# A change to a kernel

A Trainium2 kernel in raw Bass for eight cores. Each change is traced through the code before it is run; then its result is given, and at the end why.

## The inputs

From the reference program:

~~~python
kernel_name = 'mk_early_fusion_d1_tok_img1024_r4_94bd29'
~~~

The reference program's inputs, by name, type and shape, before any split over the cores:

~~~text
x: float32 [32, 3, 96, 96]
txt: float32 [32, 32, 256]
L0_tok_W: float32 [256, 768]
L0_tok_b: float32 [256]
L0_tok_pos_embd: float32 [1, 36, 256]
L0_attn_Wqkv: float32 [768, 256]
L0_attn_Wg: float32 [16, 256]
L0_attn_bg: float32 [16]
L0_attn_Wb: float32 [16, 256]
L0_attn_bb: float32 [16]
L0_attn_Wout: float32 [256, 256]
L0_ffn_router_w: float32 [256, 8]
L0_ffn_w1: float32 [8, 256, 256]
L0_ffn_w2: float32 [8, 256, 256]
L0_ffn_shared_gate_up: float32 [256, 512]
L0_ffn_shared_down: float32 [256, 256]
L0_ffn_shared_gate_w: float32 [256, 1]
~~~

## The kernel

This version passes the check below. Parts that the changes do not touch are left out, as marked.

~~~python
from contextlib import ExitStack
import concourse.bass as bass
from concourse import mybir
F32 = mybir.dt.float32
I32 = mybir.dt.int32
U32 = mybir.dt.uint32
ALU = mybir.AluOpType
ACT = mybir.ActivationFunctionType
AX = mybir.AxisListType
P = 128
CORES = 8
B_ALL = 32
B = B_ALL // CORES
D = 256
KD = D // P
H, DH = 16, 16
PATCHES, TXT = 36, 32
T = PATCHES + TXT
PD = 768
KP = PD // P
E = 8
F = 256
EPS_LN = 1e-5
EPS_N2 = 1e-24
STEPS = (PATCHES, TXT)
TILES = len(STEPS)
TOK = tuple(B * s for s in STEPS)
TOK_MAX = max(TOK)
PARTS = tuple(-(-t // P) for t in TOK)
DIMS = DH // KD
SUB = tuple(t // n for t, n in zip(TOK, PARTS))
C = 4
HALVES = 2
ROWS = DH // HALVES
LANES = B * H
assert HALVES * LANES == P
QUAD = H * HALVES
QUADS = P // QUAD
TURNS = ROWS // QUADS
CHUNKS = tuple(s // C for s in STEPS)
CHUNK0 = (0, CHUNKS[0])
KK = C * (C - 1) // 2
QK = C * (C + 1) // 2
MAGIC = 0x5F3759DF
NEWTON, ROOT_STEPS = 2 + 3 * 3, 1 + 3
KEYS_END, QUERIES_END = (NEWTON, NEWTON + ROOT_STEPS), (NEWTON + ROOT_STEPS,) * TILES
RSTD_BANK, GATE_BANK, PAIR_BANK, QK_BANK = (4, 6), (7, 7), (0, 0), (5, 7)
PAIRS_AT = (0, CHUNKS[0] * KK)
NORMS_AT = ((0, STEPS[0]), (2 * STEPS[0], 2 * STEPS[0] + STEPS[1]))
NORMS = 2 * sum(STEPS)
FIRST_NORMS = STEPS[0]
NORM_BANK = (6, 4)
LOGITS_BANK = (7, 0)
C_BIAS, C_POS = 0, KD
C_HEADS = C_POS + KD * PATCHES
C_IDENT = C_HEADS + QUAD
C_IOTA = C_IDENT + P
C_GATE = C_IOTA + E
CONSTS = C_GATE + 2
PIECES = 3
PIECE = KP // PIECES
UNITS = E + 2
UP_BANKS = 3
SUMS_AT = (9,)
FIRST_DOWN = (5, 0, 6, 1, 7, 2, 3, 4, E)
DOWN_BEFORE = 7
LATE_SUMS_BEHIND = 2
EARLY = (2, 4)
LAST_UP = (0, 1, 2, 3, 4, E, E + 1, 5, 6, 7)
# ... lines 70 to 75 stand in the diff
CELL_BANK = {(0, 0): 6, (0, 1): 1, (0, 2): 2, (1, 0): 5, (1, 1): 7}
CELL_GROUPS = tuple(CELL_BANK)
CELL_MOST = 512 // (2 * C * DH)
CELLS_AT = {(0, 2): (0, 1), (0, 5): (0, 2), (0, 8): (1, 0)}
LANE_DIMS = (((0, 6), (6, DIMS)), ((0, DIMS),))
LANES_DONE = tuple(sum(len(p) for p in LANE_DIMS[:i + 1]) for i in range(TILES))
KEY_BANK, QUERY_BANK, VALUE_BANK = ((1, 2), (3,)), ((1, 2), (1,)), 3
def group_no(i, grp):
    return sum(len(g) for g in GROUPS[:i]) + grp
def cell_end(i, grp):
    a, b = GROUPS[i][grp]
    return min(b, a + CELL_MOST)
def largest_group(solves):
    return max(GROUPS[i][grp][1] - GROUPS[i][grp][0] for i, grp in solves)
def group_of(i, c):
    return next(n for n, (a, b) in enumerate(GROUPS[i]) if a <= c < b)
SUMS = (((0, 4), (4, 7)), ((0, 3), (3, 6)))
HALVED = SUMS[1][-1][1]
SUM_END = tuple(g[-1][1] for g in SUMS)
SUM0 = (0, len(SUMS[0]))
READS = 2
OLAST0 = (0, CHUNKS[0] - SUM_END[0])
WARM_PIECE, WARM_MEAN = (9, 2, 3), 2
WARM_OUT, WARM_TURN, WARM_NORM = 10, 3, 5
POOL_AHEAD = 1
LANES_PLAN = (0, 3, 2, 0, 0, 0, 0, 0, 0)
PREPARE_PLAN = (1, 3, 3, 2, 2, 2, 1, 0, 3)
POOL_PLAN = (5, 1, 3, 1, 2, 2, 2, 0)
FILL_FROM = 3
POOL_CLEARED = 1 + 2 * TILES
POOL_WEIGHTS = 5
WEIGHTS_AT = ((4, 1), (5, 1), (6, 1))
OUTPUTS_AT = {}
def fused_block(nc, patches, txt, consts, w_patch, w_qkvg, w_out, w_router, w_up, w_down, w_shared_up,
                w_shared_down, outs):
    with ExitStack() as ctx:
        def sb(name, shape, dt=F32):
            return ctx.enter_context(nc.sbuf_tensor(name, shape, dt))
        def per_tile(name, shape_of, dt=F32):
            return [sb(f"{name}{i}", shape_of(i), dt) for i in range(TILES)]
        def sem(name):
            return ctx.enter_context(nc.semaphore(name))
        cst = sb("cst", [P, CONSTS])
        patch_room = sb("patch_room", [P, KP * (D + TOK[0])])
        wp = patch_room[:, 0:KP * D].rearrange("p (k d) -> p k d", k=KP)
        xin = patch_room[:, KP * D:].rearrange("p (k t) -> p k t", k=KP)
        wq_room = sb("wq_room", [P, KD * (3 * D + 2 * QUAD)])
        wq = wq_room[:].rearrange("p (k d) -> p k d", k=KD)
        wo = sb("wo", [P, TURNS, D])
        wo_mean = sb("wo_mean", [P, TURNS])
        wr = sb("wr", [P, KD, E + 1])
        wu = sb("wu", [P, E, KD, F])
        wd = sb("wd", [P, E, KD, D])
        wsu = sb("wsu", [P, KD, 2 * F])
        wsd = sb("wsd", [P, KD, D])
        mean_w = sb("mean_w", [P, P])
        half_gate = sb("half_gate", [P, 2])
        minus_half = sb("minus_half", [P, max(PARTS)])
        ident = cst[:, C_IDENT:C_IDENT + P]
        heads_of = cst[:, C_HEADS:C_IDENT]
        dims_of = sb("dims_of", [P, DIMS, QUAD])
        h = per_tile("h", lambda i: [P, KD, TOK[i]])
        h1 = per_tile("h1", lambda i: [P, KD, TOK[i]])
# ... lines 139 to 148 left out
        q_s, k_s, q_sq, k_sq = ([heads(n, i) for i in range(TILES)] for n in range(4))
        v_s = [heads(4, i, "p (k b t) -> p k b t") for i in range(TILES)]
# ... lines 151 to 159 left out
        key_norms = [inv[:, NORMS_AT[i][0]:NORMS_AT[i][0] + STEPS[i]] for i in range(TILES)]
        query_norms = [inv[:, NORMS_AT[i][1]:NORMS_AT[i][1] + STEPS[i]] for i in range(TILES)]
# ... lines 162 to 174 left out
        S = sb("S", [P, sum(CHUNKS), ROWS, DH])
# ... lines 176 to 201 left out
        comb = per_tile("comb", lambda i: [SUB[i], PARTS[i], E + 1])
        cb = wq_room[:, 0:(E + 1) * TOK[0]].rearrange("p (t e) -> p e t", e=E + 1)
        hs = [room[:, 0:(E + 1) * KD * TOK[i]].rearrange("p (e k t) -> p e k t", e=E + 1, k=KD)
              for i, room in enumerate((heads_room, patch_room))]
        hprod = per_tile("hprod", lambda i: [P, KD, TOK[i]])
        out_s = [sb("out_s0", [P, KD, TOK[0]]), sb("out_s1", [TOK[1], D])]
        comb_d = nc.dram_tensor("comb_d", [TOK[0], E + 1], F32).ap()
        bank = [ctx.enter_context(nc.psum_tensor(f"bank{n}", [P, 512], F32)) for n in range(8)]
# ... lines 210 to 242 left out
        out_stored = [sem(f"out_stored{i}") for i in range(TILES)]
        (pe_patch, pe_mean, pe_var, pe_rstd, pe_k, pe_q, pe_gate, pe_v, pe_klanes, pe_vlanes, pe_qlanes, pe_n2, pe_kk, pe_qk, pe_lane_rstd, pe_sums, pe_turned, pe_wout,
         pe_router, pe_up, pe_down, pe_last_down, pe_h1) = (
            sem(n) for n in ("pe_patch", "pe_mean", "pe_var", "pe_rstd", "pe_k", "pe_q", "pe_gate", "pe_v", "pe_klanes", "pe_vlanes",
                             "pe_qlanes", "pe_n2",
                             "pe_kk", "pe_qk", "pe_lane_rstd", "pe_sums", "pe_turned", "pe_wout", "pe_router", "pe_up", "pe_down",
                             "pe_last_down", "pe_h1"))
# ... lines 250 to 259 left out
        (dve_const, dve_h, dve_xc, dve_vare, dve_x2, dve_kkp, dve_n2, dve_z, dve_newton, dve_beta, dve_gi, dve_bgi,
         dve_first, dve_A, dve_xk, dve_solve, dve_X, dve_PQ, dve_prod, dve_w, dve_terms, dve_S, dve_o,
         dve_h1, dve_lg, dve_z9, dve_route, dve_comb, dve_hprod, dve_hw, dve_out, dve_scaled, dve_acc) = (
            sem(n) for n in ("dve_const", "dve_h", "dve_xc", "dve_vare", "dve_x2", "dve_kkp", "dve_n2", "dve_z",
                             "dve_newton", "dve_beta", "dve_gi", "dve_bgi", "dve_first", "dve_A", "dve_xk", "dve_solve",
                             "dve_X", "dve_PQ", "dve_prod", "dve_w", "dve_terms", "dve_S", "dve_o",
                             "dve_h1", "dve_lg", "dve_z9", "dve_route", "dve_comb", "dve_hprod", "dve_hw",
                             "dve_out", "dve_scaled", "dve_acc"))
        block = ctx.enter_context(nc.Block())
        def norm_no(phase, i):
            return phase * TILES + i
        def solves(eng, i, grp, at, counted, keys_done, product_done, done, room, pairs=None):
            a, b = GROUPS[i][grp]
            def keys():
                eng.wait_ge(k_in, LANES_DONE[i])
                eng.wait_ge(dve_first, i + 1)
                eng.tensor_tensor(X[i][:, a:b, :, ROWS:], kin[i].rearrange("p j (n c) -> p n c j", c=C)[:, a:b],
                                  first_k[i][:, a:b].unsqueeze(3).to_broadcast([P, b - a, C, DH]), ALU.mult)\
                   .then_inc(keys_done, 1)
            def product(s):
                left = C - 1 - s
                if s == 0:
                    eng.wait_ge(dve_A, (i + 1) * (C - 1))
                    eng.wait_ge(keys_done, at + 1)
                    eng.wait_ge(pool_xv, group_no(i, grp) + 1)
                    if pairs is not None:
                        eng.wait_ge(act_pairs, C - 1)
                if at or s:
                    eng.wait_ge(done, counted * (C - 1) + s)
                shape = [P, b - a, left, ROWS + DH]
                eng.tensor_tensor(room[:, 0:b - a, 0:left], X[i][:, a:b, s:s + 1].to_broadcast(shape),
                                  (A[i] if pairs is None else pairs)[:, a:b, s + 1:C, s].unsqueeze(3).to_broadcast(shape), ALU.mult)\
                   .then_inc(product_done, 1)
            def subtract(s):
                left = C - 1 - s
                eng.wait_ge(product_done, counted * (C - 1) + s + 1)
                eng.tensor_tensor(X[i][:, a:b, s + 1:C], X[i][:, a:b, s + 1:C], room[:, 0:b - a, 0:left],
                                  ALU.subtract).then_inc(done, 1)
            return [keys] + [part for s in range(C - 1) for part in (lambda s=s: product(s), lambda s=s: subtract(s))]
        def key_products(eng, i, done):
            eng.wait_ge(act_k, i + 1)
            k = k_s[i].rearrange("p b k (n c) -> p (b k) n c", c=C)
            out = kk_prod[i][:].rearrange("p b k n s -> p (b k) n s")
            for c in range(1, C):
                at = c * (c - 1) // 2
                eng.tensor_tensor(out[:, :, :, at:at + c],
                                  k[:, :, :, c:c + 1].to_broadcast([P, B * KD, CHUNKS[i], c]), k[:, :, :, 0:c],
                                  ALU.mult).then_inc(done, 1)
        @block.sync
        def _(sp):
            for n in range(PIECES):
                at = slice(n * PIECE, (n + 1) * PIECE)
                sp.dma_start(xin[:, at], patches[:, at]).then_inc(ld_patch[n], 16)
            sp.dma_start(wp[:, KP - 1:], w_patch[:, KP - 1:]).then_inc(ld_wpatch[PIECES - 1], 16)
            sp.dma_start(h[1][:], txt).then_inc(ld_txt, 16)
            sp.dma_start(wq[:, :, D:2 * D], w_qkvg[:, :, D:2 * D]).then_inc(ld_wk, 16)
            sp.wait_ge(pe_qk, TILES)
            sp.dma_start(wo[:], w_out).then_inc(ld_out, 16)
            sp.dma_start(wr[:], w_router).then_inc(ld_router, 16)
            sp.dma_start(wu[:], w_up).then_inc(ld_up, 16)
            sp.dma_start(wsu[:], w_shared_up).then_inc(ld_shared, 16)
            sp.dma_start(wsd[:], w_shared_down).then_inc(ld_shared, 16)
            sp.dma_start(wd[:], w_down).then_inc(ld_down, 16)
            sp.wait_ge(dve_comb, 1)
            sp.dma_start(comb_d.rearrange("(n s) e -> s n e", n=PARTS[0]), comb[0][:]).then_inc(comb_stored, 16)
            sp.wait_ge(pe_v, TILES)
# ... lines 326 to 339 stand in the diff
                for n, (l, r) in enumerate(pairs):
                    mm = pe.matmul(dst, l, r, start=(n == 0), stop=(n == len(pairs) - 1))
                if done is not None:
                    mm.then_inc(done, 1)
            def means(i):
                if i == 0:
                    pe.wait_ge(dve_h, 1)
                else:
                    pe.wait_ge(ld_txt, 16)
                matmuls(stats(0, i)[:, 0:TOK[i]], [(mean_w[:], h[i][:, d, :]) for d in range(KD)], pe_mean)
            def attended_means(i):
                matmuls(bank[4][:, 0:TOK[i]],
                        [(mean_w[:], h[i][:, d, :]) for d in range(KD)]
                        + [(wo_mean[:, n:n + 1].to_broadcast([P, P]), o_heads[i][:, n]) for n in range(TURNS)], pe_mean)
            def variances(phase, i):
                n, s = norm_no(phase, i), SUB[i]
                pe.wait_ge(act_sq, n + 1)
                for part in range(PARTS[i]):
                    matmuls(stats(phase, i)[0:s, VAR + part:VAR + part + 1],
                            [(sq[i][:, d, part * s:(part + 1) * s], mean_w[:, 0:1]) for d in range(KD)],
                            pe_var if part == PARTS[i] - 1 else None)
            def deviations(i):
                s = SUB[i]
                pe.wait_ge(pool_rstd, norm_no(1, i) + 1)
                for part in range(PARTS[i]):
                    matmuls(stats(1, i)[:, RSTD + part * s:RSTD + (part + 1) * s],
                            [(rstd[i][:, part:part + 1].to_broadcast([s, P]), ident[0:s, 0:s])],
                            pe_rstd if part == PARTS[i] - 1 else None)
            def by_lane(dst, pairs_of, done):
                for b in range(B):
                    matmuls(dst[b * QUAD:(b + 1) * QUAD], pairs_of(b), done if b == B - 1 else None)
            def lane_deviations(i):
                t, s = STEPS[i], SUB[i]
                def of(col):
                    def pairs(b):
                        part, first = divmod(b * t, s)
                        return [(col[:, part:part + 1].to_broadcast([s, QUAD]), ident[0:s, first:first + t])]
                    return pairs
                if i == 1:
                    pe.wait_ge(dve_n2, 1)
                pe.wait_ge(dve_vare, i + 1)
                by_lane(bank[RSTD_BANK[i]][:, t:2 * t], of(vare[i]), None)
                pe.wait_ge(pool_rstd, i + 1)
                by_lane(bank[RSTD_BANK[i]][:, 0:t], of(rstd[i]), pe_lane_rstd)
            def project(i, m, blk):
                t, first = TOK[i], m * D + blk * P
                if i == 0 and m == 0 and blk == 0:
                    pe.wait_ge(k_in, 1)
                if i >= 1 and blk == 0:
                    pe.wait_ge((act_qsq, act_ksq, v_in)[m], i)
                    if m == 1:
                        pe.wait_ge(k_in, LANES_DONE[0])
                if i == 0 and blk == 0:
                    pe.wait_ge((ld_wq, ld_wk, ld_wvg)[m], 16)
                matmuls(bank[1 + m][:, blk * t:(blk + 1) * t],
                        [(wq[:, d, first:first + P], xc[i][:, d, :]) for d in range(KD)],
                        (pe_q, pe_k, pe_v)[m] if blk == KD - 1 else None)
            def gates(i):
                t = STEPS[i]
                if i == 0:
                    pe.wait_ge(ld_wvg, 16)
                else:
                    pe.wait_ge(dve_z, 1)
                for m in range(2):
                    first = 3 * D + m * QUAD
# ... lines 405 to 409 left out
            def key_lanes(i, part):
# ... lines 411 to 415 left out
                else:
                    pe.wait_ge(act_k, TILES)
                    pe.wait_ge(v_in, TILES)
                dims_by_lane(i, part, KEY_BANK, k_s[i], pe_klanes)
            def query_lanes(i, part):
                if i == 0 and part == 0:
                    pe.wait_ge(act_qsq, TILES)
                elif i == 0:
                    pe.wait_ge(act_ksq, TILES)
                else:
                    pe.wait_ge(act_q, TILES)
# ... lines 427 to 458 left out
            def query_products(i):
                pe.wait_ge(pool_qkp, (i + 1) * C)
                if i == 0:
                    pe.wait_ge(dve_vare, TILES)
                else:
                    pe.wait_ge(dve_z, TILES)
# ... lines 465 to 509 left out
            def up(i, u, dst, x):
# ... lines 511 to 515 left out
                for f in range(KD):
                    cols = slice(f * P, (f + 1) * P)
                    shared = slice((u - E) * F + f * P, (u - E) * F + (f + 1) * P)
                    matmuls(dst[:, f * t:(f + 1) * t],
                            [(wu[:, u, d, cols] if u < E else wsu[:, d, shared], x[:, d, :]) for d in range(KD)],
                            pe_up if f == KD - 1 else None)
            def first_up(u):
                if u < UP_BANKS:
                    pe.wait_ge(dve_terms, CHUNKS[0])
                    pe.wait_ge((q_in, q_in, k_in)[u], LANES_DONE[1])
                else:
                    old = u - UP_BANKS
                    if old < EARLY[0]:
                        pe.wait_ge(dve_scaled, old + 1)
                    else:
                        pe.wait_ge(act_hs, old + 1)
                if u < EARLY[0]:
                    pe.wait_ge(dve_xc, norm_no(1, 0) + 1)
                else:
                    pe.wait_ge(dve_x2, 1)
                up(0, u, bank[1 + u % UP_BANKS], xc[0] if u < EARLY[0] else x2[0])
            def down(n):
                e, t = FIRST_DOWN[n], TOK[0]
                if n == 0:
                    pe.wait_ge(ld_down, 16)
                    pe.wait_ge(dve_PQ, TILES * C)
                    pe.wait_ge(dve_terms, CHUNKS[0] + cell_end(1, 0))
                if e < POOL_WEIGHTS:
                    pe.wait_ge(pool_hw, e + 1)
                else:
                    pe.wait_ge(dve_hw, e - POOL_WEIGHTS + 1)
                for blk in range(KD):
                    cols = slice(blk * P, (blk + 1) * P)
                    for f in range(KD):
                        mm = pe.matmul(bank[5 + blk][:, 0:t], wd[:, e, f, cols] if e < E else wsd[:, f, cols],
                                       hs[0][:, e, f, :], start=(n == 0 and f == 0), stop=(n == E and f == KD - 1))
                if n == E:
                    mm.then_inc(pe_down, 1)
            def last_up(n):
                u = LAST_UP[n]
                if n < len(LAST_BANKS):
                    if LAST_BANKS[n] == 4:
                        pe.wait_ge(dve_h1, TILES)
                    if n == 0:
                        pe.wait_ge(act_hs, E + 1)
                        pe.wait_ge(dve_hprod, 1)
                else:
                    old = LAST_UP[n - len(LAST_BANKS)]
                    if old < EARLY[1]:
                        pe.wait_ge(dve_scaled, EARLY[0] + old + 1)
                    elif old == E + 1:
                        pe.wait_ge(dve_hprod, TILES)
                    else:
                        pe.wait_ge(act_hs, E + 2 + LAST_HIDDEN.index(old))
                if u < EARLY[1]:
                    pe.wait_ge(dve_xc, norm_no(1, 1) + 1)
                else:
                    pe.wait_ge(dve_x2, TILES)
                up(1, u, bank[LAST_BANKS[n % len(LAST_BANKS)]], xc[1] if u < EARLY[1] else x2[1])
            def last_down(n):
                e = LAST_DOWN[n]
                if n < 2:
                    pe.wait_ge(dve_out, 1)
                else:
                    pe.wait_ge(dve_acc, n - 1)
                if e == E:
# ... lines 582 to 590 stand in the diff
                tr.then_inc(pe_h1, 1)
            def warm(n):
                for _ in range(n):
                    pe.matmul(bank[3][:, 0:P], mean_w[:], mean_w[:], start=True, stop=True)
            pe.wait_ge(dve_const, 1)
            for n in range(PIECES):
                warm(WARM_PIECE[n])
                pe.wait_ge(ld_patch[n], 16)
                pe.wait_ge(ld_wpatch[n], 32 if n == PIECES - 1 else 16)
                for blk in range(KD):
                    for k in range(n * PIECE, (n + 1) * PIECE):
                        mm = pe.matmul(bank[(7, 6)[blk]][:, 0:TOK[0]], wp[:, k, blk * P:(blk + 1) * P], xin[:, k, :],
                                       start=(k == 0), stop=(k == KP - 1))
                    if n == PIECES - 1:
                        mm.then_inc(pe_patch, 1)
            warm(WARM_MEAN)
            means(0)
            means(1)
            pe.wait_ge(dve_xc, 1)
            project(0, 1, 0)
            variances(0, 0)
            project(0, 1, 1)
            gates(0)
            lane_deviations(0)
            first_key_norms()
            variances(0, 1)
            key_lanes(0, 0)
            key_lanes(0, 1)
            for blk in range(KD):
                project(0, 2, blk)
            key_products(0)
            value_lanes(0)
            gates(1)
            lane_deviations(1)
            for blk in range(KD):
                project(0, 0, blk)
            for blk in range(KD):
                project(1, 1, blk)
            other_norms(0, 1)
            for blk in range(KD):
                project(1, 2, blk)
            for blk in range(KD):
                project(1, 0, blk)
            other_norms(1, 0)
            other_norms(1, 1, pe_n2)
            key_products(1)
            value_lanes(1)
            query_products(0)
            query_lanes(0, 0)
            query_lanes(0, 1)
            key_lanes(1, 0)
            query_products(1)
            query_lanes(1, 0)
            pe.wait_ge(dve_PQ, C)
            output_sums(0, 0)
            pe.wait_ge(k_in, LANES_DONE[1])
            output_sums(0, 1)
            warm(WARM_OUT)
            heads_turned(0)
            warm(WARM_TURN)
            attention_out(0)
            attended_means(0)
            warm(WARM_NORM)
            variances(1, 0)
# ... lines 655 to 690 left out
        def _(act):
            act.preload_act_table_set("silu_and_others")
            for n in range(PIECES):
                at = slice(n * PIECE, min((n + 1) * PIECE, KP - 1))
                act.dma_start(wp[:, at], w_patch[:, at]).then_inc(ld_wpatch[n], 16)
            act.dma_start(cst[:], consts).then_inc(ld_const, 16)
            act.dma_start(wq[:, :, 2 * D:], w_qkvg[:, :, 2 * D:]).then_inc(ld_wvg, 16)
            act.dma_start(wq[:, :, 0:D], w_qkvg[:, :, 0:D]).then_inc(ld_wq, 16)
# ... lines 699 to 730 left out
            def lanes(dst, i, part, banks, ready, done):
                act.wait_ge(ready, (i and LANES_DONE[i - 1]) + part + 1)
                by_dim = dst[i][:].rearrange("p (k j) t -> p k j t", k=KD)
                act.activation(by_dim[:, :, slice(*LANE_DIMS[i][part])], lane_block(banks[i][part], i, part), ACT.Copy)\
# ... lines 735 to 770 left out
            def cells(i, grp):
                a, b = GROUPS[i][grp][0], cell_end(i, grp)
                keys, ends = cell_operands(i, grp)
                if (i, grp) == (0, 0):
                    act.wait_ge(act_guard, TILES)
# ... lines 776 to 794 left out
            def pairs():
                act.wait_ge(dve_A, TILES * (C - 1))
                for s in range(C - 1):
                    act.activation(pairs_kept[:, :, s + 1:C, s], A[1][:, :, s + 1:C, s], ACT.Copy).then_inc(act_pairs, 1)
            def output_weight_means():
                act.wait_ge(ld_out, 16)
                for n in range(TURNS):
                    act.activation(sq[n][:].rearrange("p k t -> p (k t)")[:, 0:D], wo[:, n], ACT.Copy, scale=1.0 / D,
# ... lines 803 to 812 left out
            def hidden(e):
                if e < EARLY[0]:
                    act.wait_ge(dve_scaled, e + 1)
                    src = hs[0][:, e]
# ... lines 817 to 819 left out
                act.activation(hs[0][:, e], src, ACT.Silu).then_inc(act_hs, 1)
            def last_hidden(e):
                n = LAST_UP.index(e)
                if e < EARLY[1]:
                    act.wait_ge(dve_scaled, EARLY[0] + e + 1)
                    src = hs[1][:, e]
                else:
                    act.wait_ge(pe_up, UNITS + n + 1)
                    src = blocks(LAST_BANKS[n % len(LAST_BANKS)], 1)
                act.activation(hs[1][:, e], src, ACT.Silu).then_inc(act_hs, 1)
            def last_tokens_turned():
                act.wait_ge(pe_h1, 1)
                act.activation(out_s[1][:], bank[7][0:TOK[1], 0:D], ACT.Copy).then_inc(act_h1, 1)
# ... lines 833 to 899 left out
        def _(pool):
            pool.memset(minus_half[:], -0.5).then_inc(pool_const, 1)
            for i in range(TILES):
# ... lines 903 to 910 left out
            def query_products(i):
# ... lines 912 to 915 left out
                for c in range(C):
                    at = c * (c + 1) // 2
                    pool.tensor_tensor(out[:, :, :, at:at + c + 1],
                                       q[:, :, :, c:c + 1].to_broadcast([P, B * KD, CHUNKS[i], c + 1]),
                                       k[:, :, :, 0:c + 1], ALU.mult).then_inc(pool_qkp, 1)
# ... lines 921 to 928 left out
            def decays(i):
# ... lines 930 to 936 left out
                for c in range(1, C):
                    pool.wait_ge(pool_gam, i * C + c)
                    pool.tensor_tensor(gam[i][:, :, c, 0:c + 1], gam[i][:, :, c - 1, 0:c + 1],
                                       alpha[:, :, c:c + 1].to_broadcast([P, n, c + 1]), ALU.mult).then_inc(pool_gam, 1)
            def value_weights(i):
                pool.wait_ge(act_gate, i + 1)
                pool.tensor_tensor(beta_v[i][:], gate[i][:, 1], rstd_l[i][:], ALU.mult).then_inc(pool_beta, 1)
            def values(i, grp):
# ... lines 945 to 947 left out
                pool.tensor_tensor(X[i][:, a:b, :, 0:ROWS], vin[i][:].rearrange("p (n c) r -> p n c r", c=C)[:, a:b],
                                   wide(beta_v[i][:].rearrange("p (n c) -> p n c", c=C)[:, a:b], ROWS), ALU.mult)\
                    .then_inc(pool_xv, 1)
            def last_keys(i, grp):
# ... lines 952 to 954 left out
                pool.tensor_tensor(kend[i][:, a:b], by_dim(kin[i])[:, a:b], over_dims(gi[i][:, a:b, C - 1]), ALU.mult).then_inc(pool_kend, 1)
            def query_decays(i):
                inv_q = query_norms[i].rearrange("p (n c) -> p n c", c=C)
                pool.wait_ge(dve_newton, QUERIES_END[i])
                pool.tensor_tensor(first_q[i][:], gam[i][:, :, :, 0], inv_q, ALU.mult).then_inc(pool_gq, 1)
                pool.wait_ge(dve_gi, i + 1)
                pool.tensor_tensor(gq[i][:], gi[i][:], wide(inv_q, C), ALU.mult).then_inc(pool_gq, 1)
            def queries(i, grp):
# ... lines 963 to 965 left out
                pool.tensor_tensor(qdec[i][:, a:b], by_dim(qin[i])[:, a:b], over_dims(first_q[i][:, a:b]), ALU.mult).then_inc(pool_qdec, 1)
            def read_out(i, c):
                g = CHUNK0[i] + c
                grp = group_of(i, c)
                if i:
                    if c < SUM_END[0]:
                        pool.wait_ge(pe_sums, next(n + 1 for n, (a, b) in enumerate(SUMS[0]) if a <= c < b))
# ... lines 973 to 976 left out
                else:
# ... lines 978 to 981 left out
                    pool.tensor_tensor(read_slots(i, c)[:, 0:DH],
                                       S[:, g].rearrange("p r j -> p j r").unsqueeze(3).to_broadcast(shape),
                                       qdec[i][:, c].unsqueeze(2).to_broadcast(shape), ALU.mult).then_inc(pool_read, 1)
# ... lines 985 to 988 left out
                pool.tensor_tensor(read_slots(i, c)[:, DH:DH + C],
                                   W[i][:, c].rearrange("p r s -> p s r").unsqueeze(3).to_broadcast(shape),
                                   PQ[i][:, c].unsqueeze(2).to_broadcast(shape), ALU.mult).then_inc(pool_read, 1)
            def halved(c):
                half = (DH + C) // 2
                pool.wait_ge(pool_read, READS * (CHUNK0[1] + c + 1))
                pool.tensor_tensor(read[:, c, 0:half], read[:, c, 0:half], read[:, c, half:2 * half], ALU.add)\
                    .then_inc(pool_halved, 1)
            def weighted(e):
                pool.wait_ge(act_hs, e + 1)
                pool.wait_ge(comb_in, 16)
                pool.tensor_tensor(hs[0][:, e], hs[0][:, e], cb[:, e].unsqueeze(1).to_broadcast([P, KD, TOK[0]]),
                                   ALU.mult).then_inc(pool_hw, 1)
# ... lines 1002 to 1042 left out
        def _(dve):
            dve.memset(mean_w[:], 1.0 / D).then_inc(dve_const, 1)
            dve.memset(terms[:, :, :, C], 0.0).then_inc(dve_S, 1)
            dve.wait_ge(ld_const, 16)
            dve.tensor_scalar(half_gate[:], cst[:, C_GATE:C_GATE + 2], 0.5, None, ALU.mult)\
# ... lines 1048 to 1051 left out
            def patch_tokens():
                pos = cst[:, C_POS:C_HEADS].rearrange("p (k t) -> p k t", k=KD)
                for blk in range(KD):
                    dve.wait_ge(pe_patch, blk + 1)
                    ins = dve.scalar_tensor_tensor(
# ... lines 1057 to 1059 left out
                        pos[:, blk].unsqueeze(1).to_broadcast([P, B, PATCHES]), ALU.add, ALU.add)
# ... lines 1061 to 1067 left out
            def variance(phase, i):
                dve.wait_ge(pe_var, norm_no(phase, i) + 1)
                dve.tensor_scalar(vare[i][:], stats(phase, i)[0:SUB[i], VAR:VAR + PARTS[i]], EPS_LN, None, ALU.add)\
                   .then_inc(dve_vare, 1)
            def normalised(i):
                t = TOK[i]
                dve.wait_ge(pe_rstd, i + 1)
                dve.tensor_tensor(x2[i][:], xc[i][:],
                                  stats(1, i)[:, RSTD:RSTD + t].unsqueeze(1).to_broadcast([P, KD, t]), ALU.mult)\
                   .then_inc(dve_x2, 1)
            def gate_logits(i):
# ... lines 1079 to 1081 left out
                dve.tensor_tensor(gate_z[i][:], bank[GATE_BANK[i]][:, 0:2 * t].rearrange("p (m t) -> p m t", m=2),
                                  rstd_l[i][:].unsqueeze(1).to_broadcast([P, 2, t]), ALU.mult).then_inc(dve_z, 1)
# ... lines 1084 to 1090 left out
            def newton(squares, guess, half_step):
                return [lambda: dve.tensor_tensor(half_step, guess, guess, ALU.mult),
                        lambda: dve.scalar_tensor_tensor(half_step, half_step, -0.5, squares, ALU.mult, ALU.mult),
                        lambda: dve.scalar_tensor_tensor(guess, half_step, 1.5, guess, ALU.add, ALU.mult)]
            def first_inverse_norms():
# ... lines 1096 to 1104 left out
                runs = [lambda: dve.tensor_scalar(bits[:], squares.bitcast(I32), 1, None, ALU.logical_shift_right),
                        lambda: dve.tensor_scalar(guess.bitcast(I32), bits[:], -1, MAGIC, ALU.mult, ALU.add),
                        *newton(squares, guess, half_step) * 3]
                return [step(k, run) for k, run in enumerate(runs)]
            def other_inverse_norms():
# ... lines 1110 to 1121 left out
                return [step(k, run) for k, run in enumerate(runs)]
            def by_chunk(ap):
                return ap.rearrange("p j (n c) -> p n c j", c=C)
            def couplings(i):
# ... lines 1126 to 1128 left out
                def betas():
                    dve.wait_ge(dve_newton, KEYS_END[i])
                    dve.wait_ge(act_gate, i + 1)
                    dve.tensor_tensor(beta_i[i][:], gate[i][:, 1].rearrange("p (n c) -> p n c", c=C), inv_k,
                                      ALU.mult).then_inc(dve_beta, 1)
                def decays():
                    dve.wait_ge(pool_gam, (i + 1) * C)
                    dve.tensor_tensor(gi[i][:], gam[i][:, :, :, 1:C + 1],
                                      inv_k.unsqueeze(2).to_broadcast([P, n, C, C]), ALU.mult).then_inc(dve_gi, 1)
                def first():
                    dve.wait_ge(dve_beta, i + 1)
                    dve.tensor_tensor(first_k[i][:], gam[i][:, :, :, 0], beta_i[i][:], ALU.mult).then_inc(dve_first, 1)
                def weighted_decays():
                    dve.wait_ge(dve_gi, i + 1)
                    dve.tensor_tensor(bgi[i][:], gi[i][:], beta_i[i][:].unsqueeze(3).to_broadcast([P, n, C, C]),
                                      ALU.mult).then_inc(dve_bgi, 1)
                def with_products():
                    dve.wait_ge(dve_bgi, i + 1)
                    dve.wait_ge(pe_kk, i + 1)
                    for c in range(1, C):
                        at = c * (c - 1) // 2
                        dve.tensor_tensor(A[i][:, :, c, 0:c], kk[:, :, at:at + c], bgi[i][:, :, c, 0:c], ALU.mult)\
                           .then_inc(dve_A, 1)
                return [betas, decays, first, weighted_decays, with_products]
            def query_couplings(i):
                qk = qk_sums(i).rearrange("p (n s) -> p n s", s=QK)
                def couple(c):
# ... lines 1156 to 1160 left out
                    dve.tensor_tensor(PQ[i][:, :, 0:c + 1, c], qk[:, :, at:at + c + 1], gq[i][:, :, c, 0:c + 1],
                                      ALU.mult).then_inc(dve_PQ, 1)
                return [lambda c=c: couple(c) for c in range(C)]
            def outputs(i, c):
                dve.wait_ge(pool_read, READS * (CHUNK0[i] + c + 1))
                dve.tensor_reduce(o_lane[i][:, :, c * C:(c + 1) * C], read_slots(i, c).rearrange("p x r k -> p r k x"), AX.X,
                                  ALU.add).then_inc(dve_o, 1)
            def chunk(i, c, fill):
# ... lines 1169 to 1190 left out
                else:
                    dve.tensor_tensor(prod[:, :, :, 0:DH], S[:, g].unsqueeze(2).to_broadcast(shape),
                                      keys.unsqueeze(1).to_broadcast(shape), ALU.mult)\
# ... lines 1194 to 1197 left out
                    dve.tensor_reduce(W[i][:, c], prod[:], AX.X, ALU.add, negate=True).then_inc(dve_w, 1)
# ... lines 1199 to 1209 left out
                dve.tensor_tensor(terms[:, :, :, 0:C], W[i][:, c].unsqueeze(2).to_broadcast(shape),
                                  ends.unsqueeze(1).to_broadcast(shape), ALU.mult)\
# ... lines 1212 to 1216 left out
                dve.tensor_reduce(S[:, g + 1], terms[:], AX.X, ALU.add).then_inc(dve_S, 1)
# ... lines 1218 to 1221 left out
            def residual(i):
# ... lines 1223 to 1225 left out
                dve.tensor_tensor(h1[i][:], xc[i][:], bank[4][:, 0:t].unsqueeze(1).to_broadcast([P, KD, t]), ALU.add)\
                   .then_inc(dve_h1, 1)
            ROUTE = [11 + 2 * n for n in PARTS]
            def routing(i):
# ... lines 1230 to 1253 left out
                    dve.max_index(topi[i][:, part], top8[i][:, part], lg[i][:, part, 0:E]).then_inc(dve_route, 1)
                def denominators():
                    dve.wait_ge(act_t9, i + 1)
                    dve.tensor_scalar(den[i][:], t, -1.0, 1.0, ALU.mult, ALU.add).then_inc(dve_route, 1)
                def weights():
                    dve.wait_ge(dve_route, r + ROUTE[i])
                    dve.tensor_tensor(comb[i][:, :, 0:E], chosen[i][:], rsum[i][:].unsqueeze(2).to_broadcast(shape),
                                      ALU.mult).then_inc(dve_comb, 1)
                return [
                    logits, *(lambda part=part: largest(part) for part in range(n)), gate, less_largest,
                    *(lambda part=part: place(part) for part in range(n)),
                    step(0, lambda: dve.tensor_copy(topf[i][:], topi[i][:])),
                    denominators,
                    step(1, lambda: dve.tensor_tensor(mask1[i][:], iota, topf[i][:, :, 0:1].to_broadcast(shape),
                                                      ALU.is_equal)),
                    step(2, lambda: dve.reciprocal(rden[i][:], den[i][:])),
                    step(1, lambda: dve.tensor_tensor(mask2[i][:], iota, topf[i][:, :, 1:2].to_broadcast(shape),
                                                      ALU.is_equal)),
                    step(4, lambda: dve.scalar_tensor_tensor(ex[i][:], t, 1.0, rden[i][:], ALU.add, ALU.mult)),
                    step(5, lambda: dve.tensor_tensor(mask[i][:], mask1[i][:], mask2[i][:], ALU.add)),
                    step(6, lambda: dve.tensor_reduce(esum[i][:], ex[i][:], AX.X, ALU.add)),
                    step(0, lambda: dve.tensor_scalar(comb[i][:, :, E:E + 1], t9[i][:, :, E:E + 1], 0.5, 0.5, ALU.mult,
                                                      ALU.add)),
                    step(7, lambda: dve.tensor_tensor(chosen[i][:], ex[i][:], mask[i][:], ALU.mult)),
                    step(8, lambda: dve.reciprocal(rsum[i][:], esum[i][:])),
                    weights,
                ]
            def shared_product(i):
                if i == 0:
                    count, src = UNITS, bank[1 + (E + 1) % UP_BANKS]
                    dve.wait_ge(act_hs, E + 1)
                else:
                    n = LAST_UP.index(E + 1)
                    count, src = UNITS + n + 1, bank[LAST_BANKS[n % len(LAST_BANKS)]]
                    dve.wait_ge(act_hs, E + 2 + LAST_HIDDEN.index(E))
                dve.wait_ge(pe_up, count)
                dve.tensor_tensor(hprod[i][:], src[:, 0:KD * TOK[i]].rearrange("p (k t) -> p k t", k=KD), hs[i][:, E],
                                  ALU.mult).then_inc(dve_hprod, 1)
            def weighted(e):
                if e == E:
                    dve.wait_ge(dve_hprod, 1)
                else:
                    dve.wait_ge(act_hs, e + 1)
                dve.wait_ge(comb_in, 16)
                dve.tensor_tensor(hs[0][:, e], hprod[0][:] if e == E else hs[0][:, e],
                                  cb[:, e].unsqueeze(1).to_broadcast([P, KD, TOK[0]]), ALU.mult).then_inc(dve_hw, 1)
            def final():
                t = TOK[0]
                dve.wait_ge(pe_down, 1)
                for blk in range(KD):
                    ins = dve.tensor_tensor(out_s[0][:, blk], bank[5 + blk][:, 0:t], h1[0][:, blk], ALU.add)
                ins.then_inc(dve_out, 1)
            def scaled(i, e):
                if i == 0:
                    count, at = e + 1, 1 + e % UP_BANKS
                    if e == 0:
                        dve.wait_ge(pe_qlanes, LANES_DONE[1])
                else:
                    n = LAST_UP.index(e)
                    count, at = UNITS + n + 1, LAST_BANKS[n % len(LAST_BANKS)]
                dve.wait_ge(pe_up, count)
                dve.wait_ge(act_rstd, i + 1)
                dve.tensor_tensor(hs[i][:, e], blocks(at, i),
                                  rstd_all[i][:].unsqueeze(1).to_broadcast([P, KD, TOK[i]]), ALU.mult)\
# ... lines 1318 to 1331 stand in the diff
            variance(0, 0)
            key_products(dve, 0, dve_kkp)
            def solving(i, grp):
                at = DVE_SOLVES.index((i, grp))
                return solves(dve, i, grp, at, at + 1, dve_xk, dve_solve, dve_X, solve_room[at], pairs_kept if i else None)
            guarded(0)
            keys_norms, other_norms = first_inverse_norms(), other_inverse_norms()
            gate_logits(0)
            for part in keys_norms[:2] + [lambda: variance(0, 1)] + keys_norms[2:] + couplings(0):
                part()
            def first_solve(cols, ready, count):
                a, b = GROUPS[0][0]
                ready()
                for s in range(C - 1):
                    left = C - 1 - s
                    shape = [P, b - a, left, cols.stop - cols.start]
                    product = dve_room[:, 0:b - a, 0:left, cols]
                    if count + s:
                        dve.wait_ge(dve_X, count + s)
                    dve.tensor_tensor(product, X[0][:, a:b, s:s + 1, cols].to_broadcast(shape),
                                      A[0][:, a:b, s + 1:C, s].unsqueeze(3).to_broadcast(shape), ALU.mult)\
                       .then_inc(dve_solve, 1)
                    dve.wait_ge(dve_solve, count + s + 1)
                    dve.tensor_tensor(X[0][:, a:b, s + 1:C, cols], X[0][:, a:b, s + 1:C, cols], product,
                                      ALU.subtract).then_inc(dve_X, 1)
            def keys_ready():
                solving(0, 0)[0]()
                dve.wait_ge(dve_A, C - 1)
                dve.wait_ge(dve_xk, 1)
            def values_ready():
                dve.wait_ge(pool_xv, 1)
            first_solve(slice(ROWS, ROWS + DH), keys_ready, 0)
            first_solve(slice(0, ROWS), values_ready, C - 1)
            gate_logits(1)
            gaps = [[[[] for _ in range(5)] for _ in range(CHUNKS[i])] for i in range(TILES)]
            def spread(parts, places):
                for part, (i, c, gap) in zip(parts, places, strict=True):
                    gaps[i][c][gap].append(part)
            def free(i, first, gaps_of=range(5)):
                return [(i, c, gap) for c in range(first, CHUNKS[i]) for gap in gaps_of]
            gaps[0][1][2].append(lambda: guarded(1))
            spread(other_norms, [(0, 1, 2)] + [(0, 2, 0)] * 3)
            spread(solving(0, 1), [(0, 1, 1), (0, 1, 3), (0, 1, 3), (0, 1, 4), (0, 1, 4), (0, 2, 1), (0, 2, 1)])
            spread(query_couplings(0), [(0, 2, 3)] * C)
            parts = couplings(1) + solving(1, 0)
            spread(parts, free(0, FILL_FROM)[:len(parts)])
            spread(query_couplings(1), [(0, 7, 1), (0, 7, 2), (0, 7, 3), (0, 7, 4)])
            spread([lambda: outputs(0, 7), lambda: outputs(0, 8)], [(0, 8, 1), (0, 8, 2)])
            parts = ([lambda: attended(0), lambda: residual(0), lambda: variance(1, 0), lambda: normalised(0),
                      *(lambda e=e: scaled(0, e) for e in range(EARLY[0]))] + routing(0))
            spread(parts, [(1, 0, 1), (1, 0, 3), (1, 0, 4), (1, 1, 1), (1, 1, 3)] + [(1, 1, 4)] * 9 + [(1, 2, 0)] * (len(parts) - 14))
            spread([lambda e=e: weighted(e) for e in range(POOL_WEIGHTS, POOL_WEIGHTS + len(WEIGHTS_AT))],
                   [(1, *at) for at in WEIGHTS_AT])
            for c, (at, gap) in OUTPUTS_AT.items():
                gaps[1][at][gap].append(lambda c=c: outputs(1, c))
            for i in range(TILES):
                for c in range(CHUNKS[i]):
                    turn = iter(gaps[i][c])
                    def fill():
                        for part in next(turn):
                            part()
                    chunk(i, c, fill)
            for c in range(SUM_END[1] + len(OUTPUTS_AT), CHUNKS[1]):
                outputs(1, c)
# ... lines 1396 to 1411 left out
def kernel(x, txt, L0_tok_W, L0_tok_b, L0_tok_pos_embd, L0_attn_Wqkv, L0_attn_Wg, L0_attn_bg, L0_attn_Wb, L0_attn_bb,
# ... lines 1413 to 1430 left out
    w_turned = a(L0_attn_Wout).T.reshape(H, HALVES, TURNS, QUADS, D).transpose(3, 0, 1, 2, 4).reshape(P, TURNS, D)
    w_q, w_k, w_v = a(L0_attn_Wqkv).reshape(3, D, D)
    by_dim = [w.reshape(H, KD, DIMS, D).transpose(1, 0, 2, 3).reshape(D, D) for w in (w_q, w_k)]
    by_row = w_v.reshape(H, HALVES, ROWS, D).transpose(2, 0, 1, 3).reshape(D, D)
    gates = [a(w)[lane_head[0:QUAD]] for w in (L0_attn_Wg, L0_attn_Wb)]
    shared = {
# ... lines 1437 to 1442 left out
        "w_down": a(L0_ffn_w2).reshape(E, KD, P, D).transpose(2, 0, 1, 3),
# ... lines 1444 to 1455 left out
    outs = [nc.dram_tensor(f"out{i}", shape, F32, kind="ExternalOutput").ap()
            for i, shape in enumerate(((P, KD, TOK[0]), (TOK[1], D)))]
    fused_block(nc, outs=outs, **aps)
    results = run_bass_kernel_spmd(nc, ins, core_ids=list(range(CORES))).results
    image, text = (np.stack([results[c][f"out{i}"] for c in range(CORES)]) for i in range(TILES))
    image = image.reshape(CORES, P, KD, B, PATCHES).transpose(0, 3, 4, 2, 1).reshape(B_ALL, PATCHES, D)
    return np.concatenate([image, text.reshape(B_ALL, TXT, D)], axis=1)
~~~

## The check

Each version is built for the chip and then run in the instruction-level simulator with its race detector on. The run must end, and the outputs must be finite and agree with the reference within bounds. A version can fail by a data race, a semaphore race, a deadlock, NaN or inf, wrong values, a read of memory that it has not written, or a refusal by the build. The simulator fills memory that was never written with NaN and refuses most reads of bytes that still belong to an earlier tile. The race detector takes semaphore waits and drains, with what follows from them, as order. Queue order serves between TensorE's matmuls and transposes, except in the row-tile case below; on another engine it does not order a compute instruction's write after an earlier compute instruction's read, whatever the distance. It also counts as data races, when nothing orders them, two engines on one PSUM bank and 32-partition quadrant, reads included; two matmuls from different row tiles of one tiling mode into one bank and quadrant; and two Pool instructions in which different Q7 cores both read or both write the same 16 partitions, the cores being counted from each operand's start partition. A wait on an engine's compute instruction covers its earlier compute instructions. Most reads of SBUF or PSUM bytes last written under another tensor's name are refused, padding included.

## Change 1, to the kernel above

~~~diff
--- before.py
+++ after.py
@@ -70,6 +70,7 @@
 LAST_HIDDEN = tuple(u for u in LAST_UP if u <= E)
 LAST_DOWN = (0, 1, 2, 3, 4, E, 5, 6, 7)
 LAST_BANKS = (1, 2, 3, 4)
+LAST_HALVES = (slice(0, P), slice(P, D))
 GROUPS = (((0, 3), (3, 6), (6, 9)), ((0, 3), (3, 8)))
 DVE_SOLVES = ((0, 0), (0, 1), (1, 0))
 POOL_SOLVES = ((0, 2), (1, 1))
@@ -326,14 +327,13 @@
             sp.wait_ge(comb_stored, 16)
             sp.dma_start(wq_room[:, 0:(E + 1) * TOK[0]], comb_d.rearrange("t e -> (t e)").unsqueeze(0)
                          .to_broadcast([P, (E + 1) * TOK[0]])).then_inc(comb_in, 16)
-            for i in range(TILES):
-                if i == 0:
-                    sp.wait_ge(dve_out, 1)
-                else:
-                    sp.wait_ge(dve_acc, E + 1)
-                sp.dma_start(outs[i], out_s[i][:]).then_inc(out_stored[i], 16)
-            for i in range(TILES):
-                sp.wait_ge(out_stored[i], 16)
+            sp.wait_ge(dve_out, 1)
+            sp.dma_start(outs[0], out_s[0][:]).then_inc(out_stored[0], 16)
+            for half, cols in enumerate(LAST_HALVES):
+                sp.wait_ge(dve_acc, E + 1 + half)
+                sp.dma_start(outs[1][:, cols], out_s[1][:, cols]).then_inc(out_stored[1], 16)
+            sp.wait_ge(out_stored[0], 16)
+            sp.wait_ge(out_stored[1], 32)
         @block.tensor
         def _(pe):
             def matmuls(dst, pairs, done=None):
@@ -582,9 +582,11 @@
                     pe.wait_ge(dve_hprod, TILES)
                 else:
                     pe.wait_ge(act_hs, E + 2 + LAST_HIDDEN.index(e))
-                matmuls(bank[5 + n % 2][0:TOK[1], 0:D],
-                        [(hprod[1][:, f, :] if e == E else hs[1][:, e, f, :],
-                          wd[:, e, f, :] if e < E else wsd[:, f, :]) for f in range(KD)], pe_last_down)
+                parts = (slice(0, D),) if n < E else LAST_HALVES
+                for cols in parts:
+                    matmuls(bank[5 + n % 2 if cols.start == 0 else LAST_BANKS[-1]][0:TOK[1], cols],
+                            [(hprod[1][:, f, :] if e == E else hs[1][:, e, f, :],
+                              wd[:, e, f, cols] if e < E else wsd[:, f, cols]) for f in range(KD)], pe_last_down)
             def last_tokens_turned():
                 for blk in range(KD):
                     tr = pe.transpose(bank[7][0:TOK[1], blk * P:(blk + 1) * P], h1[1][:, blk, :], ident)
@@ -1318,14 +1320,16 @@
                    .then_inc(dve_scaled, 1)
             def added(n):
                 e = LAST_DOWN[n]
-                dve.wait_ge(pe_last_down, n + 1)
                 if n == 0:
                     dve.wait_ge(act_h1, 1)
                     dve.wait_ge(dve_comb, TILES)
                 else:
                     dve.wait_ge(dve_acc, n)
-                dve.scalar_tensor_tensor(out_s[1][:], bank[5 + n % 2][0:TOK[1], 0:D], comb[1][:, 0, e:e + 1],
-                                         out_s[1][:], ALU.mult, ALU.add).then_inc(dve_acc, 1)
+                for half, cols in enumerate((slice(0, D),) if n < E else LAST_HALVES):
+                    dve.wait_ge(pe_last_down, n + 1 + half)
+                    products = bank[5 + n % 2 if cols.start == 0 else LAST_BANKS[-1]][0:TOK[1], cols]
+                    dve.scalar_tensor_tensor(out_s[1][:, cols], products, comb[1][:, 0, e:e + 1],
+                                             out_s[1][:, cols], ALU.mult, ALU.add).then_inc(dve_acc, 1)
             patch_tokens()
             centred(0)
             centred(1)
~~~

### Trace

1. The diff in its order.
- Constants: `LAST_HALVES = (slice(0, P), slice(P, D))`, that is columns 0:128 and 128:256.
- Sync queue: the store loop becomes one store of `out_s[0]` and two column stores of `out_s[1]`. These wait for `dve_acc` at `E + 1 + half`; the end waits become 16 on `out_stored[0]` and 32 on `out_stored[1]`.
- TensorE `last_down`: trips with `n < E` stay whole. Trip n = 8 becomes two groups, into bank 5 and bank `LAST_BANKS[-1]`, each incrementing `pe_last_down`.
- VectorE `added`: the wait on `pe_last_down` moves into a loop, and trip 8 becomes two instructions, each incrementing `dve_acc`.

2. Names and slices. P = 128 and D = 256 are set above the new constant, and `LAST_BANKS = (1, 2, 3, 4)` stands one line before it, so `LAST_BANKS[-1]` is 4. `cols.start == 0` holds for `slice(0, D)` and `slice(0, P)` and fails for `slice(P, D)`. Trips 0 to 7 therefore use bank `5 + n % 2` as before. Trip 8 uses bank 5 for columns 0:128 and bank 4 for 128:256. `parts`, `products`, `half` and `cols` are local to their functions, so no other closure changes meaning.

3. Which trips are split? `LAST_DOWN = (0, 1, 2, 3, 4, E, 5, 6, 7)` has nine entries, and E = 8. The test is on the position `n`, not on the expert `e`. At n = 5, e = 8 and n < 8, so `wsd[:, f, cols]` takes all 256 columns with one group. At n = 8, e = 7, so `wd[:, 7, f, cols]` takes 128 columns twice. Both functions use the same test, so producer and consumer split the same trip.

4. `pe_last_down` by hand. `matmuls` puts one increment on the last matmul of a call. n = 0 gives 1, n = 4 gives 5, n = 7 gives 8, and n = 8 gives 9 then 10. `added` waits for `n + 1 + half`: 1 at n = 0, 5 at n = 4, 8 at n = 7, then 9 and 10. Each wait names exactly the group whose bank is read next. The Trainium skill's TensorE page says matmuls complete in program order, so the value 9 cannot come from the second half.

5. `dve_acc` by hand. The increments are 1 to 8 for n = 0 to 7, then 9 and 10. `added(8)` first waits for 8, so both of its halves start after `added(7)` finished writing `out_s[1]`. Does half 1 need a wait for 9? It reads and writes columns 128:256 only, while half 0 touches 0:128; there is no shared byte. `last_down` waits for at most `n - 1` = 7, which the added tenth increment does not disturb.

6. Bank 5 at trip 8. The last reader of bank 5 is `added(6)`, whose increment makes `dve_acc` 7. `last_down(8)` runs `pe.wait_ge(dve_acc, n - 1)` with 7. The write is ordered after that read. `added(7)` may still be running, but it reads bank 6.

7. Bank 4 is the new destination. Could something still be reading it when the second group starts? `last_up(n)` uses `LAST_BANKS[n % 4]`, so bank 4 serves n = 3 (unit 3) and n = 7 (unit 5).
- Unit 3 is below `EARLY[1]` = 4, so it is read by `scaled(1, 3)` on VectorE. `last_up(7)` takes `old = LAST_UP[3]` = 3 and waits for `dve_scaled` at 2 + 3 + 1 = 6, so that read is over.
- Unit 5 is read by `last_hidden(5)` on ScalarE: `src = blocks(LAST_BANKS[n % len(LAST_BANKS)], 1)`. `LAST_HIDDEN` is (0, 1, 2, 3, 4, 8, 5, 6, 7), so unit 5 has index 6 and makes `act_hs` 16, after the nine increments of the first tile.
- `last_down(8)` has e = 7, index 8, and waits for `act_hs` at 8 + 2 + 8 = 18, beyond 16. A wait on a ScalarE compute instruction covers its earlier compute instructions.
The bank is free of that read.

8. Other users of bank 4. `shared_product(1)` has n = `LAST_UP.index(9)` = 6, bank 3. Unit E sits at n = 5, bank 2; units 6 and 7 sit at n = 8 and 9, banks 1 and 2. `residual` reads bank 4 earlier, and `last_up(3)` waits for `dve_h1` at `TILES` before overwriting it. Where `stats(1, 1)` lies is in a left-out line. If it were bank 4, `normalised(1)` is covered by the `dve_x2` wait of `last_up(7)`, whose unit is 5. No later reader of bank 4 appears in the printed code.

9. Could a later `last_up` write into bank 4 after the second half? Unit 7 is `last_up(9)`. `last_hidden(7)` needs `pe_up` at 10 + 9 + 1 = 20, the last of all ups. Reaching `act_hs` 18 therefore means that every up has already been issued and completed, including `last_up(7)`.

10. Bank conflicts during trip 8. VectorE half 0 reads bank 5 while TensorE may be writing bank 4: two banks, hence no collision. Half 1 reads bank 4 only after `pe_last_down` is 10, and that group's last matmul is done by then. Each group starts with `start=True`; the Trainium skill's PSUM page says this clears the written bits of that bank and the quadrants written. In bank 4 no accumulation group is open, and in bank 5 the first half's group is closed before the second begins. The halves do not disturb each other.

11. Operand legality. Matmul output [128, 128] fp32 at column 128 of bank 4 occupies bytes 512 to 1023 of the bank. `hs[1][:, 7, f, :]` is 128 by 128, and `wd[:, 7, f, cols]` is [128, 128]. The VectorE instruction has one PSUM tensor, one SBUF tensor and an SBUF pointer scalar, all starting at partition 0. `products`, input and output are all 128 columns wide.

12. Does moving the `pe_last_down` wait lose an order? At n = 0 the three waits still all precede the instruction, in another order. At n = 8 the wait for `dve_acc` 8 precedes both halves. TensorE waits on nothing that VectorE yields only after trip 8, so there is no cycle.

13. Stores. Store half 0 waits for 9 and reads columns 0:128 while VectorE may write 128:256: disjoint bytes. Store half 1 waits for 10. In DRAM the halves are disjoint columns of each row, so no order between the two stores is needed. `out_stored[1]` receives 16 + 16, and its only printed wait is for 32, which needs both in full. The DMA page's warning about an intermediate count on a shared semaphore does not bite, since nothing waits for 16. Total output bytes are all written.

14. Weighing. Arithmetic per column is unchanged, and counts agree on all three engines. The riskiest new access is the second group's write into bank 4; `pe.wait_ge(act_hs, E + 2 + LAST_HIDDEN.index(e))` at 18 closes it. What remains is left-out code that might use `pe_last_down`, `dve_acc` or bank 4 late; nothing printed points there. The forecast is a pass.

Verdict before the run: it passes the check (chance of passing: 92 in 100).

### Result

The version passed the check. It also gave the right result on a Trainium2 chip.

## Why change 1 passed

A near version failed with a data race:

~~~text
PsumBankConflict: PSUM bank conflict (core 0): DVE READ(bank5) and the earlier PE WRITE(bank5) both use PSUM bank 5, partitions 0-31, and nothing orders them: the earlier instruction is PE instruction #613 and engine DVE is only synchronized with PE instructions through #611.
Prior Instruction I-841 :  PE Matmult out=[dt.float32@bank5_set+128:[[512, 128], [1, 128]]] in=[dt.float32@wd_set+3968:[[4096, 128], [1, 128]], dt.float32@patch_room_set+1920:[[2400, 128], [1, 128]]] start_tensor_calc=False stop_tensor_calc=True tile_size=(128, 128) tile_position=(0, 0)  update:S[pe_last_down]++1
[cut]
~~~

From that version to this one:

~~~diff
--- before.py
+++ after.py
@@ -585,5 +585,5 @@
                 parts = (slice(0, D),) if n < E else LAST_HALVES
                 for cols in parts:
-                    matmuls(bank[5 + n % 2][0:TOK[1], cols],
+                    matmuls(bank[5 + n % 2 if cols.start == 0 else LAST_BANKS[-1]][0:TOK[1], cols],
                             [(hprod[1][:, f, :] if e == E else hs[1][:, e, f, :],
                               wd[:, e, f, cols] if e < E else wsd[:, f, cols]) for f in range(KD)], pe_last_down)
@@ -1328,5 +1328,6 @@
                 for half, cols in enumerate((slice(0, D),) if n < E else LAST_HALVES):
                     dve.wait_ge(pe_last_down, n + 1 + half)
-                    dve.scalar_tensor_tensor(out_s[1][:, cols], bank[5 + n % 2][0:TOK[1], cols], comb[1][:, 0, e:e + 1],
+                    products = bank[5 + n % 2 if cols.start == 0 else LAST_BANKS[-1]][0:TOK[1], cols]
+                    dve.scalar_tensor_tensor(out_s[1][:, cols], products, comb[1][:, 0, e:e + 1],
                                              out_s[1][:, cols], ALU.mult, ALU.add).then_inc(dve_acc, 1)
             patch_tokens()
~~~

The easiest place to break is the last trip, n = 8, where one result became two groups. `dve.wait_ge(pe_last_down, n + 1 + half)` lets VectorE read the first half at count 9 while TensorE is still writing the second.

The near version put both halves in `bank[5 + n % 2]`, which is bank 5. The message names exactly that pair: a VectorE read of bank 5 against the PE write `bank5_set+128`, the second half, with VectorE synchronized only through an earlier PE instruction. The columns are disjoint, but the rule counts bank and 32-partition quadrant. The check states it, and the Trainium skill's PSUM page says the same of silicon.

The line that differs, `bank[5 + n % 2 if cols.start == 0 else LAST_BANKS[-1]]`, sends columns 128:256 to bank 4 in both the matmul and the read. `dve_acc` cannot protect the second group: TensorE waits for only 7 there, and VectorE's first half may start once the first group and `added(7)` are done, with the second group still running.

Bank 4 is free by then. Its last up-projection there, unit 5, is read by `last_hidden`, which makes `act_hs` 16, and `pe.wait_ge(act_hs, E + 2 + LAST_HIDDEN.index(e))` waits for 18 at e = 7.

The trace in hindsight. Step 10 decided it, with steps 7 and 9 freeing bank 4: the two halves use different banks, so the read at count 9 cannot collide with the second group's write. The recounts hold: `pe_last_down` 9 and 10, `dve_scaled` 6, `act_hs` 16 and 18, `pe_up` 20.

Step 8 rested on left-out code for where `stats(1, 1)` lies, and step 14 left open unseen users of bank 4 and of the two semaphores. The pass finds no conflict there in the simulator, and the chip run gave the right result.

To carry over. When a PSUM result is split so that another engine reads the first part while TensorE writes the second, check that the parts lie in different banks (or quadrants), not only in different columns, and that the new bank's last reader is waited for.
